# A change to a kernel

A Trainium2 kernel in raw Bass. Each change is traced through the code before it is run; then its result is given, and at the end why.

## The kernel

This version passes the check below. Parts that the changes do not touch are left out, as marked.

~~~python
from contextlib import ExitStack
import concourse.bass as bass
from concourse import mybir
ALU = mybir.AluOpType
ACT = mybir.ActivationFunctionType
AX = mybir.AxisListType
F32 = mybir.dt.float32
F16 = mybir.dt.float16
BF16 = mybir.dt.bfloat16
U8 = mybir.dt.uint8
U32 = mybir.dt.uint32
P = 128
B, S, D = 4, 256, 128
I = S // P
NT = B * I
# ... lines 16 to 28 left out
KT = 2 * S // P
HP2 = H2 // 2
# ... lines 31 to 59 left out
def weight_chunks(m, d):
# ... lines 61 to 70 left out
    for c in range(E3 // 2):
        out.append((d.w2[2 * c:2 * c + 2, :, :].rearrange("e (f p) n -> p (e f) n", p=P), 2 * FT * D,
# ... lines 73 to 80 left out
def build(nc, x, ctx_in, mask, g_x, g_f, w_i, b_i, w_f, b_f, ln_w, Wq0, Wkv0, Ws, Wd, Wo0,
          gm, bm, gl, bl, Wq1, Wk1, Wv1, Wo1, gate_w, w1, b1, w2, b2, out):
    with ExitStack() as stack:
# ... lines 84 to 86 left out
        def share(arena, words, *parts):
            area = stack.enter_context(nc.sbuf_tensor(arena, [P, words], F32))
            views = []
            for at, shape, dt in parts:
                n = 1
                for k in shape:
                    n *= k
                used = n if dt == F32 else n // 2
                assert at + used <= words, arena
                v = area[:, at:at + used]
                if dt != F32:
                    v = v.bitcast(dt)
                if len(shape) > 1:
                    names = "abcd"[:len(shape)]
                    v = v.rearrange("p (%s) -> p %s" % (" ".join(names), " ".join(names)), **dict(zip(names, shape)))
                views.append(v)
            return views
# ... lines 104 to 107 left out
        bk = [banks[:, i, :] for i in range(8)]
# ... lines 109 to 121 left out
        m.iota_h = sb("iota_h", [P, SLOT_CHUNK], F16)
        m.identh, m.trih, m.onesh, m.b2h, m.b2l = (sb(n, [P, P], F16) for n in ("identh", "trih", "onesh", "b2h", "b2l"))
        m.wi_row = sb("wi_row", [NH0, 3 * D])
        m.wf_row = sb("wf_row", [NH0, 3 * D])
# ... lines 126 to 129 left out
        m.lnw = sb("lnw", [P, D])
# ... lines 131 to 139 left out
        m.wo0 = sb("wo0", [P, 3, D])
        m.wo1 = sb("wo1", [P, HP2, D])
# ... lines 142 to 144 left out
        m.b2 = sb("b2", [E3, D])
        m.stage, m.hot = share("stage", N_STAGE * STAGE, (0, (N_STAGE, STAGE), F32), (0, (2, NT - I, SLOT_CHUNK), F16))
        m.wq1h, m.wq1l, m.wk1h, m.wk1l, m.wv1h, m.wv1l = (
            sb(n, [P, INNER], F16) for n in ("wq1h", "wq1l", "wk1h", "wk1l", "wv1h", "wv1l"))
        NQ, NW = H1 * E1 * DH1, E3 * FF // 2
        m.wq0h, m.wq0l, m.wkv0h, m.wkv0l, m.w1h, m.w1l, m.w2h, m.w2l = share("weights", 4 * NW,
              (0, (NQ,), F16), (NQ // 2, (NQ,), F16), (NQ, (2 * NQ,), F16), (2 * NQ, (2 * NQ,), F16),
              (0, (E3, FF), F16), (NW, (E3, FF), F16), (2 * NW, (E3, FT, D), F16), (3 * NW, (E3, FT, D), F16))
        NV = KT * H2 * (DH2 + 1) // 2
        HALVES_AT = I * M_ROWS + 5 * W0
        m.prod, m.acc, m.v2h, m.v2l, m.ao, m.hTh, m.hTl, m.hf, m.ohT, *work_early = share("work", 16 * HD1,
              (0, (2, E1, HD1), F32), (2 * E1 * HD1, (3, I, HD1), F32),
              (0, (KT, H2, DH2 + 1), F16), (NV, (KT, H2, DH2 + 1), F16), (2 * NV, (I, INNER), F32),
              (0, (HRING, FT, P), F16), (HRING * FT * P // 2, (HRING, FT, P), F16), (HRING * FT * P, (HRING, FT, P), F32),
              (2 * NV + I * INNER, (ORING, (NT - I) * P), F16),
              (0, (I, M_ROWS), F32), (I * M_ROWS, (W0,), F32), (I * M_ROWS + W0, (2, W0), F32), (I * M_ROWS + 3 * W0, (3, W0), BF16),
              *((HALVES_AT + k * NT * P // 2, (NT, P), F16) for k in range(4)))
        m.xnT, m.cT, m.vx, m.ho, m.aoT, m.xdT = share("work0", 3 * NT * P + NT * NH0,
              (0, (NT, P), F32), (NT * P, (NT, P), F32), (2 * NT * P, (NT, NH0, DH0 + 1), F32),
              (0, (I, HD1), F32), (0, (I, HP2, P), F32),
              (2 * NT * P, (NT, P), F32))
        m.xt = sb("xt", [P, NT, D])
        m.ct = sb("ct", [P, NT, D])
        m.st = sb("st", [P, NT, 6])
        m.mv = sb("mv", [P, NT, 2])
        m.rs = sb("rs", [P, NT])
        m.st2 = sb("st2", [P, NT, 6])
        m.mv2 = sb("mv2", [P, NT, 2])
# ... lines 173 to 178 stand in the diff
            sb(n, [P, I, B, NH0]) for n in ("ig", "fg", "tmp_a", "tmp_b", "logf", "Ft", "at", "mlog", "en"))
        m.a3, m.M16, m.M_rest, m.Mp, m.xTh, m.xTl, m.cTh, m.cTl = work_early
        m.M16, m.M_rest, m.Mp = (a[0:M_ROWS] for a in (m.M16, m.M_rest, m.Mp))
        m.M3 = sb("M3", [M_ROWS, W0], BF16)
        m.sel3 = sb("sel3", [M_ROWS, PART_AT], BF16)
        m.Dm = sb("Dm", [P, 2, W0])
        m.C = sb("C", [P, 2, W0])
        m.absc, m.nrm, m.rn, m.s32, m.v32, m.r32 = (
            sb(n, [P, I * NH0]) for n in ("absc", "nrm", "rn", "s32", "v32", "r32"))
        m.hh = sb("hh", [P, I * NH0, DH0])
        m.hc = sb("hc", [P, I * NH0, DH0])
        m.sq = sb("sq", [P, I * NH0, DH0])
        m.sg = sb("sg", [P, I, 2 * G1])
        m.cmp = sb("cmp", [P, I * 2 * H1, E1, E1 - 1], BF16)
        m.cnt = sb("cnt", [P, I * 2 * G1])
# ... lines 194 to 201 stand in the diff
              *((k * NT1, (4, S), F16) for k in range(4)),
              *((4 * NT1 + k * NV1, (I, H1, DH1 + 1), F16) for k in range(2)),
              *((PT_AT + k * 512, (2, 4, P), F16) for k in range(2)),
              *((k * KT * 512, (2, KT, 512), F16) for k in range(2)),
              *(((2 * SLOTS[0] * g + k * SLOTS[g]) // 2, (SLOTS[g],), F16) for g in range(2) for k in range(2)))
        m.xsh, m.xsl = slots_T[0::2], slots_T[1::2]
        m.den = sb("den", [P, 8])
        m.z = sb("z", [P, I, E1 * DH1])
        m.zT = sb("zT", [P, 3, P])
        m.xT32 = sb("xT32", [P, I, P])
        m.n2 = sb("n2", [P, I, D])
        m.q2h = sb("q2h", [P, 4, S], F16)
        m.q2l = sb("q2l", [P, 4, S], F16)
        m.k2h = sb("k2h", [P, 2, 2 * S], F16)
        m.k2l = sb("k2l", [P, 2, 2 * S], F16)
        m.nmax = sb("nmax", [P, 2, I, 2], BF16)
        m.lg = sb("lg", [P, NT, E3])
        m.m8 = sb("m8", [P, NT, 8])
        m.ix8 = sb("ix8", [P, NT, 8], U32)
        m.ixf = sb("ixf", [P, NT])
        m.lgm = sb("lgm", [P, NT, E3])
        m.ex8 = sb("ex8", [P, NT, E3])
        m.sum8 = sb("sum8", [P, NT])
        m.wmax = sb("wmax", [P, NT])
        m.oh8 = sb("oh8", [P, NT + 2, E3], F16)
        m.over = sb("over", [P, E3, E3])
        m.nt8, m.cum8, m.base8 = (sb(n, [P, E3]) for n in ("nt8", "cum8", "base8"))
        m.place = sb("place", [P, NT - I, E3])
        m.slot = sb("slot", [P, NT])
        m.slot16 = sb("slot16", [P, NT], F16)
        m.srow = sb("srow", [P, NT * P], F16)
# ... lines 233 to 235 left out
        m.sel8 = sb("sel8", [P, N_TILES], F16)
        m.yh = sb("yh", [P, YRING, D], F16)
        m.yl = sb("yl", [P, YRING, D], F16)
# ... lines 239 to 335 left out
        s.c_pj_free = sem("c_pj_free")
# ... lines 337 to 339 left out
        s.c_P_lo = sem("c_P_lo")
        s.c_exp_done = sem("c_exp_done")
        s.c_O_ready = sem("c_O_ready")
        s.c_O_free = sem("c_O_free")
# ... lines 344 to 346 left out
        s.x3_var = sem("x3_var")
        s.x3_rstd = sem("x3_rstd")
# ... lines 349 to 410 left out
        def pe_b(pe, turn, between):
# ... lines 412 to 446 left out
            def step(b, h, more):
# ... lines 448 to 471 left out
                if 1 <= h <= H1:
# ... lines 473 to 475 left out
                    for i in range(I):
                        for j in range(I):
                            ins = turn(bank[:, (j * I + i) * P:(j * I + i + 1) * P], m.Pr[:, g % 2, i * S + j * P:i * S + (j + 1) * P])
# ... lines 479 to 493 left out
            def project_z(b, i):
                pe.wait_ge(s.zT_copied, b * I + (i + 1))
                for c in range(3):
                    w = min(P, E1 * DH1 - c * P)
                    ins = pe.matmul(bank_pj[i][:, 3 * P:3 * P + D], m.zT[0:w, c, :], m.wo0[0:w, c, :], start=(c == 0), stop=(c == 2))
# ... lines 499 to 547 left out
        def act_b(act):
# ... lines 549 to 559 left out
            def step(b, h, more):
# ... lines 561 to 565 left out
                if h < H1:
                    act.wait_ge(s.nm_ready, b * H1 + (h + 1 + RING))
                    act.wait_ge(s.T_ready, b * T1 + (4 + h - 1))
                    for i in range(I):
                        ins = act.activation(m.Pr[:, h % 2, i * S:(i + 1) * S], bank_S[h % 2][:, i * S:(i + 1) * S], ACT.Exp,
# ... lines 571 to 603 left out
        def latent_high(act, b):
            act.wait_ge(s.lat_ready, b + 1)
            act.activation(m.kvTh[:, b, S:2 * S], m.ct[:, b * I:(b + 1) * I, :].rearrange("p i c -> p (i c)"), ACT.Copy).then_inc(s.lat_hi, 1)
        def latent_stats(dve, stats, batches, k):
# ... lines 608 to 613 left out
            stats(lambda t: src[:, tiles[t], :], len(tiles), m.st, m.mv, s.x2_var)
        def latent_norm(dve, batches, k):
# ... lines 616 to 619 left out
            for t in range(len(tiles)):
                ins = dve.tensor_scalar(m.ct[:, tiles[t], :], src[:, tiles[t], :], m.mv[:, t, 0:1], m.rs[:, t:t + 1], ALU.subtract, ALU.mult)
# ... lines 622 to 625 left out
        def latent_low(dve, b, bank):
# ... lines 627 to 629 left out
            dve.tensor_tensor(m.kvTl[:, b, S:2 * S], lat, m.kvTh[:, b, S:2 * S], ALU.subtract).then_inc(s.lat_lo, 1)
        def dve_b(dve, ch, stats, between):
# ... lines 632 to 699 left out
            def add_x2(b, i):
                dve.wait_ge(s.wo_ready, b * I + (i + 1 + 1))
                xi = m.xt[:, b * I + i, :]
                dve.scalar_tensor_tensor(xi, bank_pj[i][:, 3 * P:3 * P + D], m.gf[:, 0:1], xi, ALU.mult, ALU.add).then_inc(s.x2_ready, 1)
# ... lines 704 to 751 left out
        def pool_b(pool, ch, rstd, split):
# ... lines 753 to 768 left out
            def latent_rstd(k):
                n = (B - 1) * I if k < 2 else I
                rstd(k + 1, m.mv[:, 0:n, 1], m.rs[:, 0:n], s.x2_var, s.x2_rstd)
            def attend(b, more):
                if more:
                    for k in range(SUMS):
                        sums(b + 1, k)
                else:
                    for k in range(2):
                        latent_rstd(k)
                        split(N_W1 + 2 + k)
                for i in range(I if more else 1):
                    pool.wait_ge(s.z_ready, b * I + (i + 1))
                    t = m.prod[:, i, :, :].rearrange("p e (h c) -> p e h c", h=H1)
                    ch.link(pool.tensor_tensor(t[:, :, 0:4, :], t[:, :, 0:4, :], t[:, :, 4:8, :], ALU.add))
                    ch.link(pool.tensor_tensor(t[:, :, 0:2, :], t[:, :, 0:2, :], t[:, :, 2:4, :], ALU.add))
                    pool.tensor_tensor(m.z[:, i, :].rearrange("p (e c) -> p e c", e=E1), t[:, :, 0, :], t[:, :, 1, :], ALU.add).then_inc(s.z_sum, 1)
                    pool.wait_ge(s.z_sum, b * I + (i + 1))
                    pool.sem_inc(s.prod_free, 1)
            for k in range(SUMS):
                sums(0, k)
            with pool.Fori(0, B - 1) as b:
                ch.loop(b, POOL_STEPS_B)
                attend(b, True)
            ch.end_loop(B - 1)
            for n in range(N_W0, N_W1 + 2):
                if n == N_W1:
                    pool.wait_ge(s.pj_ready, B * X1)
                split(n)
            attend(B - 1, False)
            return latent_rstd
        HALF = NT // 2
        STEPS_C = B * HP2
# ... lines 802 to 807 stand in the diff
        def c_jobs(t):
            b, n = divmod(t, HP2)
            nb, nn = divmod(t + 2, HP2)
            later = nb < B
            jobs = {}
            if n % 2 == 0 and later:
                jobs["c"] = ("q", nb, nn)
            elif n in (1, 3) and b >= 1:
                jobs["c"] = ("ao", b - 1, n // 2, 1)
            elif t == 3:
                jobs["c"] = ("lat", B - 1)
            elif n in (5, 7):
                jobs["c"] = ("ao", b, n // 2 - 2, 0)
            if later:
                jobs["f"] = ("k", nb, nn)
            if n == 0:
                jobs["h"] = ("v", b, KT - 1, 0)
            elif n <= KT:
# ... lines 826 to 832 stand in the diff
        AFTER = [("ao", B - 1, i, 1) for i in range(I)]
        job_no, hi_no, k_no, v_no = {}, {}, {}, {}
        ordered = [((-1, p), j) for p, j in enumerate(BEFORE)]
        for t in range(STEPS_C):
            ordered += [((t, p), j) for p, j in c_jobs(t).items()]
        ordered += [((STEPS_C, p), j) for p, j in enumerate(AFTER)]
        for place, j in ordered:
            hi_no[place] = sum(1 for p in job_no if dict(ordered)[p][0] not in ("ao", "lat"))
            job_no[place] = len(job_no)
            if j[0] == "k":
                k_no[j[1] * HP2 + j[2]] = job_no[place]
            if j[0] == "v":
                v_no[j[1] * 2 + j[3]] = job_no[place]
        PJ, PJ_HI = 3 * HP2, 3 * HP2 - 2 * I
        for t in range(SPLIT_AT, STEPS_C - HP2 - 3):
            assert all(job_no[t + HP2, p] == job_no[t, p] + PJ and hi_no[t + HP2, p] == hi_no[t, p] + PJ_HI for p in "cfh")
        N_JOBS = len(job_no)
        PAIRS, EXPS = 2 * HP2, 3 * HP2
        def three(pe, o, ah, al, bh, bl):
            pe.matmul(o, ah, bh, start=True, stop=False)
            pe.matmul(o, ah, bl, start=False, stop=False)
            return pe.matmul(o, al, bh, start=False, stop=True)
        def pe_c(pe, turn):
            pe.wait_ge(s.T_free, B * T1 + RING)
            pe.wait_ge(s.O_free, B * O1 + RING)
            pe.wait_ge(s.x2_ready, I + B * I)
            pe.wait_ge(s.lat_lo, B - 1)
            for n in range(N_W0, N_W1):
                pe.wait_ge(s.w_split, n + 1)
            pe.wait_ge(s.kv_free, 2)
            def job(it, place, j):
                n = job_no[place]
                if n >= 2:
                    pe.wait_ge(s.c_pj_free, it * PJ + (n - 1))
                bank, kind = bank_pj2[n % 2], j[0]
                if kind == "v":
# ... lines 869 to 872 left out
                    ins = three(pe, bank[:, :], m.kvTh[:, it + b, r], m.kvTl[:, it + b, r], m.wv1h[:, w], m.wv1l[:, w])
                elif kind == "k":
# ... lines 875 to 877 left out
                    ins = three(pe, bank[:, :], m.wk1h[:, w], m.wk1l[:, w], m.kvTh[:, it + b, :], m.kvTl[:, it + b, :])
                elif kind == "q":
                    _, b, hp = j
                    lat = slice(S, 2 * S)
                    for k in range(2):
                        w = slice((hp + k) * P, (hp + k + 1) * P)
                        ins = three(pe, bank[:, k * S:(k + 1) * S], m.wq1h[:, w], m.wq1l[:, w],
                                    m.kvTh[:, it + b, lat], m.kvTl[:, it + b, lat])
                elif kind == "ao":
                    _, b, i, half = j
                    pe.wait_ge(s.c_O_free, it * HP2 + (b * HP2 + 4 * half + 4))
# ... lines 889 to 903 left out
            def row_max(it, p, i):
                if i == 0:
                    pe.wait_ge(s.c_pj_free, it * PJ + (k_no[p] + 1))
                    if p >= 3:
                        pe.wait_ge(s.c_O_free, it * HP2 + (p - 2))
# ... lines 909 to 916 left out
            def scores_T(it, p, half):
                if p >= 1:
                    pe.wait_ge(s.c_exp_done, it * EXPS + (3 * (p - 1) + 2 + half))
# ... lines 920 to 938 left out
            def values(it, p, t):
                pe.wait_ge(s.c_P_lo, it * EXPS + (3 * p + 3))
                if t < STEPS_C - 1:
                    pe.wait_ge(s.c_max_done, it * PAIRS + (2 * t + 4))
                else:
                    pe.wait_ge(s.c_O_free, p)
                if p % 4 == 0:
                    pe.wait_ge(s.c_pj_free, it * PJ + (v_no[p // 4] + 1))
                for u in range(4):
                    o = bank_out[:, u * (DH2 + 1):(u + 1) * (DH2 + 1)]
                    head = 2 * (p % HP2) + u // 2
                    for kt in range(KT):
                        ph, pl = (x[:, p % 2, kt, u * P:(u + 1) * P] for x in (m.Ph, m.Pl))
                        vh, vl = (v[:, kt, head, :] for v in (m.v2h, m.v2l))
                        pe.matmul(o, ph, vh, start=(kt == 0), stop=False)
                        pe.matmul(o, ph, vl, start=False, stop=False)
                        ins = pe.matmul(o, pl, vh, start=False, stop=(kt == KT - 1))
                ins.then_inc(s.c_O_ready, 1)
            def project_ao(it, i, done, bank):
                pe.wait_ge(s.c_pj_free, it * PJ + (done + 1))
                for c in range(HP2):
                    ins = pe.matmul(bank[:, 0:D], m.aoT[:, i, c, :], m.wo1[:, c, :], start=(c == 0), stop=(c == HP2 - 1))
                ins.then_inc(s.c_wo_ready, 1)
            def step(it, t):
                jobs, b, n = c_jobs(t), t // HP2, t % HP2
                scores_T(it, t, 0)
                if t + 1 < STEPS_C:
                    row_max(it, t + 1, 0)
# ... lines 967 to 972 stand in the diff
                less_max(it, t, 1)
                for place in "fh":
                    if place in jobs:
                        job(it, (t, place), jobs[place])
                if t >= 1:
                    values(it, t - 1, t)
                if b >= 1 and n in (2, 4):
                    project_ao(it, n // 2 - 1, job_no[t - 1, "c"], bank_wo)
            for p, j in enumerate(BEFORE):
                job(0, (-1, p), j)
                if p == 2:
                    row_max(0, 0, 0)
                if p == 3:
                    row_max(0, 0, 1)
            for t in range(SPLIT_AT):
                step(0, t)
            for it in range(B - 1):
                for t in range(SPLIT_AT, SPLIT_AT + HP2):
# ... lines 991 to 1009 stand in the diff
            turn_tiles(bk[4], NEW_TILES).then_inc(s.xd_new, 1)
            dispatch(pe, 2)
            experts = load_experts(pe, mybir.EngineType.PE, 0)
            pe.wait_ge(s.xd_copied, 1)
            logits(pe, 1)
            dispatch(pe, 3)
            return experts
        def act_c(act):
            act.wait_ge(s.maskb_ready, 1)
            act.wait_ge(s.v2_ones, 1)
            def high_norm(bank, tiles, done):
                w = (tiles[1] - tiles[0]) * P
                act.activation(m.xdT[:, slice(*tiles), :].rearrange("p t c -> p (t c)"), bank[:, 0:w], ACT.Copy).then_inc(done, 1)
            def high(it, place, j):
                n, kind = job_no[place], j[0]
                if kind == "lat":
                    latent_high(act, j[1])
                if kind in ("ao", "lat"):
                    return
                act.wait_ge(s.c_pj_ready, it * PJ + (n + 1))
                bank = bank_pj2[n % 2]
                if kind == "norm":
                    high_norm(bank, NORM_TILES[j[1]], s.c_pj_hi)
                    return
                if kind == "v":
                    dst, src = m.v2h[:, j[2], j[3] * 8:j[3] * 8 + 8, 0:DH2], heads2(bank[:, :])
                elif kind == "k":
                    dst, src = m.k2h[:, j[2] % 2, :], bank[:, :]
# ... lines 1038 to 1040 left out
            def exps(it, p, r, between=None):
                act.wait_ge(s.c_S_ready, it * PAIRS + (2 * p + r // 2 + 1))
                if p >= 1:
                    act.wait_ge(s.c_P_lo, it * EXPS + (3 * (p - 1) + r + 1))
                if r == 0 and p % HP2 == 0:
                    act.wait_ge(s.maskbias_ready, it + (p // HP2 + 1))
                if r < 2:
                    src, bias = banks[:, 2:4, r * S:(r + 1) * S], m.maskbias[:, r:r + 1]
                    hi, full = (a.rearrange("p (h c) -> p h c", h=2) for a in (m.Ph[:, p % 2, r, :], m.Pf[:, r, :]))
                else:
                    src, bias = banks[:, 4:6, :].rearrange("p h (k c) -> p h k c", k=2), 0.0
                    hi, full = (a.rearrange("p k (h c) -> p h k c", h=2) for a in (m.Ph[:, p % 2, 2:4, :], m.Pf[:, 2:4, :]))
# ... lines 1053 to 1055 left out
                act.activation(hi, src, ACT.Exp, scale=DH2 ** -0.5, bias=bias).then_inc(s.c_exp_done, 1)
            def step(it, t):
# ... lines 1058 to 1063 left out
                if t % HP2 == HP2 - 1 and t + 1 < STEPS_C:
                    act.wait_ge(s.c_exp_done, it * EXPS + (3 * t + 2))
                    settle(act, s.settled_act)
                    take_bias(it + (t // HP2 + 1))
# ... lines 1068 to 1075 left out
            for t in range(SPLIT_AT):
                step(0, t)
            for it in range(B - 1):
                for t in range(SPLIT_AT, SPLIT_AT + HP2):
                    step(it, t)
            for t in range(STEPS_C - HP2 + SPLIT_AT, STEPS_C):
# ... lines 1082 to 1091 left out
            high_norm(bk[4], NEW_TILES, s.xd_copied)
# ... lines 1093 to 1095 left out
        def dve_c(dve, ch, stats):
# ... lines 1097 to 1099 left out
            def norm_stats(tiles):
                stats(lambda t: m.xt[:, tiles[0] + t, :], tiles[1] - tiles[0], m.st, m.mv, s.x3_var)
            def norm(k, tiles):
                dve.wait_ge(s.x3_var, k)
                dve.wait_ge(s.x3_rstd, k)
                for t in range(*tiles):
                    c = t - tiles[0]
                    ins = dve.tensor_scalar(m.ct[:, t, :], m.xt[:, t, :], m.mv[:, c, 0:1], m.rs[:, c:c + 1], ALU.subtract, ALU.mult)
                ins.then_inc(s.x3n_ready, 1)
            def low(it, place, j):
                n, kind = job_no[place], j[0]
# ... lines 1111 to 1117 left out
                elif kind == "lat":
                    latent_low(dve, j[1], bank)
                    dve.wait_ge(s.lat_lo, j[1] + 1)
                    dve.sem_inc(s.c_pj_free, 1)
                    return
                elif kind == "norm":
                    dve.wait_ge(s.c_pj_free, n)
                    dve.sem_inc(s.c_pj_free, 1)
# ... lines 1126 to 1134 left out
                ins.then_inc(s.c_pj_free, 1)
            def take_max(it, p, i):
                dve.wait_ge(s.c_M_ready, it * PAIRS + (2 * p + i + 1))
                dve.tensor_reduce(m.nmax[:, p % 2, i, :], banks[:, 6:8, :], AX.X, ALU.max, negate=True).then_inc(s.c_max_done, 1)
            def valid_keys(b):
                dve.wait_ge(s.lat_lo, b + 1)
                for kv in (m.kvTh, m.kvTl):
                    ins = dve.copy_predicated(kv[:, b, 0:S], m.masked[:, b, :], kv[:, b, S:S + 1].to_broadcast([P, S]))
                ins.then_inc(s.keys_ready, 1)
            def add_x3(it, b, i, bank):
                dve.wait_ge(s.c_wo_ready, it * I + (b * I + i + 1))
                xi = m.xt[:, it * I + (b * I + i), :]
                return dve.scalar_tensor_tensor(xi, bank[:, 0:D], m.gx[:, 1:2], xi, ALU.mult, ALU.add)
            def take_out(it, p):
                dve.wait_ge(s.c_O_ready, it * HP2 + (p + 1))
                O = bank_out[:, 0:4 * (DH2 + 1)].rearrange("p (h i c) -> p h i c", h=2, i=I)
                den = m.den[:, 4 * (p % 2):4 * (p % 2) + 4]
                ch.link(dve.reciprocal(den.rearrange("p (h i) -> p h i", h=2), O[:, :, :, DH2]))
                at = p % HP2 * P
                dst = m.ao[:, :, at:at + P].rearrange("p i (h c) -> p h i c", h=2)
                return dve.tensor_tensor(dst, O[:, :, :, 0:DH2], den.rearrange("p (h i) -> p h i", h=2).unsqueeze(3).to_broadcast([P, 2, I, DH2]), ALU.mult)
            def step(it, t):
                jobs, b, n = c_jobs(t), t // HP2, t % HP2
                more = t + 1 < STEPS_C
                if more:
                    take_max(it, t + 1, 0)
                if "c" in jobs:
                    low(it, (t, "c"), jobs["c"])
                if more:
# ... lines 1164 to 1169 stand in the diff
                        ins = add_x3(it, b - 1, n // 2 - 1, bank_wo)
                    ins.then_inc(s.c_O_free, 1)
                if "h" in jobs:
                    low(it, (t, "h"), jobs["h"])
            valid_keys(0)
            for p, j in enumerate(BEFORE):
                low(0, (-1, p), j)
                if p == 2:
                    take_max(0, 0, 0)
                if p == 3:
                    take_max(0, 0, 1)
            for t in range(SPLIT_AT):
                step(0, t)
                if t < 3:
                    if t > 0:
                        latent_norm(dve, [B - 1], 1 + t)
                    if t < 2:
                        latent_stats(dve, stats, [B - 1], 2 + t)
                        valid_keys(1 + t)
                if t == 3:
                    valid_keys(B - 1)
            for it in range(B - 1):
# ... lines 1192 to 1218 stand in the diff
            route(dve, ch, 1)
        def pool_c(pool, ch, rstd, split, latent_rstd):
            pool.wait_ge(s.z_last, 1)
            pool.memset(m.v2h[:, :, :, DH2], 1.0)
            pool.memset(m.v2l[:, :, :, DH2], 0.0).then_inc(s.v2_ones, 1)
            for n in range(N_W1 + N_EARLY, N_WALL):
                split(n)
            def low_exps(it, p):
                for r in range(3):
                    kts = slice(r, r + 1) if r < 2 else slice(2, 4)
                    pool.wait_ge(s.c_exp_done, it * EXPS + (3 * p + r + 1))
                    pool.tensor_tensor(m.Pl[:, p % 2, kts, :], m.Pf[:, kts, :], m.Ph[:, p % 2, kts, :], ALU.subtract).then_inc(s.c_P_lo, 1)
            for t in range(SPLIT_AT):
                low_exps(0, t)
                if t < 2:
                    latent_rstd(2 + t)
            for it in range(B - 1):
                for t in range(SPLIT_AT, SPLIT_AT + HP2):
                    low_exps(it, t)
                    if it == 1 and t == SPLIT_AT:
                        counters(pool, ch)
                    if it == 1 and t == SPLIT_AT + 2:
# ... lines 1241 to 1254 stand in the diff
        def counters(pool, ch):
            pool.iota(m.iota_i[:, :], pattern=[[1, SLOT_CHUNK]], base=0, channel_multiplier=0)
            ch.link(pool.iota(m.iota_ip[:, :], pattern=[[0, 1]], base=0, channel_multiplier=1))
            pool.tensor_copy(m.iota_h[:, :], m.iota_i[:, :])
            pool.tensor_copy(m.iota_p[:, :], m.iota_ip[:, :])
            ch.link(pool.tensor_copy(m.iota_f[:, :], m.iota_i[:, 0:2 * E3]))
            pool.tensor_scalar(m.iota_tile[:, :], m.iota_f[:, 0:E3], float(P), 0.0, ALU.mult, ALU.add).then_inc(s.d_const, 1)
        def matrices(pool, ch):
            pool.memset(m.oh8[:, :, :], 0.0)
            pool.memset(m.onesh[:, :], 1.0)
            pool.memset(m.identh[:, :], 0.0)
            pool.memset(m.trih[:, :], 1.0)
            pool.memset(m.b2h[:, :], 0.0)
            ch.link(pool.memset(m.b2l[:, :], 0.0))
            pool.affine_select(out=m.identh[:, :], in_=m.identh[:, :], compare_op=ALU.not_equal, fill=1.0, base=0,
                               pattern=[[-1, P]], channel_multiplier=1)
            pool.affine_select(out=m.trih[:, :], in_=m.trih[:, :], compare_op=ALU.is_ge, fill=0.0, base=0,
                               pattern=[[1, P]], channel_multiplier=-1)
            ch.link(pool.tensor_scalar(m.b2h[0:E3, :], m.b2[:, :], 1.0, 0.0, ALU.mult, ALU.add))
# ... lines 1274 to 1281 stand in the diff
        def logits(pe, g):
            lo, hi = ROUTED[g]
            for t in range(lo, hi):
                ins = pe.matmul(LOGIT_BANK[g][:, (t - lo) * E3:(t - lo + 1) * E3], m.xdT[:, t, :], m.gate[:, :], start=True, stop=True)
            ins.then_inc(s.rt_ready, 1)
        def ranks(pe, g):
            lo, hi = ROUTED[g]
            n, bank = hi - lo, RANK_BANK[g]
            pe.wait_ge(s.oh_ready, g + 1)
            oh = m.oh8[:, OH_AT[g]:OH_AT[g] + n + 1, :]
            pe.matmul(bank[:, 0:(n + 1) * E3], m.trih[:, :], oh.rearrange("p t e -> p (t e)"), start=True, stop=False)
            for t in range(n):
                ins = pe.matmul(bank[:, (t + 1) * E3:(n + 1) * E3].rearrange("p (t e) -> p t e", e=E3), m.onesh[:, :],
                                oh[:, t:t + 1, :].to_broadcast([P, n - t, E3]), start=False, stop=(t == n - 1))
            ins.then_inc(s.rank_ready, 1)
        def row_piece(k):
            return ((0, 4, bk[4]), (4, NT - I, bk[5]), (NT - I, NT, bk[5]))[k]
        def slot_rows(pe, g):
            pe.wait_ge(s.slot_ready, g + 1)
            for k in ((0, 1), (2,))[g]:
                lo, hi, bank = row_piece(k)
                for t in range(lo, hi):
                    ins = pe.matmul(bank[:, (t - lo) * P:(t - lo + 1) * P], m.slot16[:, t:t + 1].to_broadcast([P, P]), m.identh[:, :],
                                    start=True, stop=True)
                ins.then_inc(s.srow_ready, 1)
        def dispatch(pe, n):
            g, at, w = SLOT_CHUNKS[n]
            lo, hi = ROUTED[g]
            pe.wait_ge(s.xtok_ready, g + 1)
            pe.wait_ge(s.hot_ready, n + 1)
            if n >= 2:
                pe.wait_ge(s.xs_lo, n - 1)
            if n == FIRST_CHUNK[1]:
                pe.wait_ge(s.srow_copied, 3)
            for t in range(lo, hi):
                hot = m.hot[:, n % 2, t - lo, 0:w]
                pe.matmul(CHUNK_BANK[n][:, 0:w], m.xtokh[:, t, :], hot, start=(t == lo), stop=False)
                ins = pe.matmul(CHUNK_BANK[n][:, 0:w], m.xtokl[:, t, :], hot, start=False, stop=(t == hi - 1))
            ins.then_inc(s.disp_ready, 1)
        def load_experts(eng, kind, g):
            eng.wait_ge(s.texp_ready, g + 1)
            lo, out = sum(TILES[:g]), []
            for at in range(lo, lo + TILES[g], LOAD):
                hi = min(at + LOAD, lo + TILES[g])
                out += nc.values_load_multi_w_load_instructions(m.texp[0:1, at:hi], engines=[kind], min_val=0, max_val=E3 - 1,
                                                                skip_runtime_bounds_check_because="places() bounds it by E3 - 1, and it counts, so it is not negative")[1]
            return out
        def hidden(pe, n, e, between=None):
            g, j = SLOT_TILES[n]
            if n == 0:
                pe.wait_ge(s.c_pj_free, N_JOBS)
# ... lines 1333 to 1346 left out
        def outputs(pe, n, e, between=None):
# ... lines 1348 to 1352 left out
            o = bank_y[n % 2][:, 0:D]
# ... lines 1354 to 1365 left out
        def sum_bank(g, t):
            return (bk[6 + t // 4] if g == 0 else bk[4])[:, t % 4 * P:t % 4 * P + D]
# ... lines 1368 to 1385 left out
        def pe_d(pe, turn, experts):
            for n in range(2):
                hidden(pe, n, experts[n])
            for n in range(ALL):
# ... lines 1390 to 1397 left out
                if n == RANKS_AT:
                    ranks(pe, 1)
                if n == ROWS_AT:
                    slot_rows(pe, 1)
                for c in range(FIRST_CHUNK[1], len(SLOT_CHUNKS)):
                    if n == DISPATCH_AT + c - FIRST_CHUNK[1]:
                        dispatch(pe, c)
# ... lines 1405 to 1425 left out
        def y_high(act, n):
# ... lines 1427 to 1429 left out
            act.activation(m.yh[:, n % YRING, :], bank_y[n % 2][:, 0:D], ACT.Copy).then_inc(s.y_hi, 1)
# ... lines 1431 to 1452 left out
        def route(dve, ch, g):
            lo, hi = ROUTED[g]
            n, tiles = hi - lo, slice(lo, hi)
            dve.wait_ge(s.d_const, 2)
            dve.wait_ge(s.rt_ready, g + 1)
            ch.link(dve.tensor_copy(m.lg[:, tiles, :].rearrange("p t e -> p (t e)"), LOGIT_BANK[g][:, 0:n * E3]))
            for t in range(lo, hi):
                ins = dve.max(m.m8[:, t, :], m.lg[:, t, :])
            ch.link(ins)
            for t in range(lo, hi):
                ins = dve.max_index(m.ix8[:, t, :], m.m8[:, t, :], m.lg[:, t, :])
            ch.link(ins)
            ch.link(dve.tensor_copy(m.ixf[:, tiles], m.ix8[:, tiles, 0]))
            dve.tensor_tensor(m.oh8[:, OH_AT[g]:OH_AT[g] + n, :], m.iota_f[:, 0:E3].unsqueeze(1).to_broadcast([P, n, E3]),
                              wide(m.ixf[:, tiles], E3), ALU.is_equal).then_inc(s.oh_ready, 1)
            dve.tensor_tensor(m.lgm[:, tiles, :], m.lg[:, tiles, :], m.m8[:, tiles, 0:1].to_broadcast([P, n, E3]), ALU.subtract).then_inc(s.rt_nmax, 1)
        def places(dve, ch, g):
            lo, hi = ROUTED[g]
            n, J, tiles = hi - lo, TILES[g], slice(lo, hi)
            at = sum(TILES[:g])
            rank = RANK_BANK[g][:, 0:(n + 1) * E3].rearrange("p (t e) -> p t e", e=E3)
            dve.wait_ge(s.rank_ready, g + 1)
            dve.wait_ge(s.oh_ready, g + 1)
            ch.link(dve.tensor_tensor(m.over[:, :, 0:n], wide(rank[:, n, :], n), m.iota_tile[:, 0:n].unsqueeze(1).to_broadcast([P, E3, n]), ALU.is_gt))
            ch.link(dve.tensor_reduce(m.nt8[:, :], m.over[:, :, 0:n], AX.X, ALU.add))
            ch.link(dve.tensor_tensor_scan(m.cum8[:, :], m.ones[:, 0:E3], m.nt8[:, :], 0.0, ALU.mult, ALU.add))
            ch.link(dve.tensor_tensor(m.base8[:, :], m.cum8[:, :], m.nt8[:, :], ALU.subtract))
            place = m.place[:, 0:n, :]
            ch.link(dve.scalar_tensor_tensor(place, m.base8[:, :].unsqueeze(1).to_broadcast([P, n, E3]), float(P), rank[:, 0:n, :], ALU.mult, ALU.add))
            ch.link(dve.scalar_tensor_tensor(place, place, -1.0, m.oh8[:, OH_AT[g]:OH_AT[g] + n, :], ALU.add, ALU.mult))
            ch.link(dve.tensor_reduce(m.slot[:, tiles], place, AX.X, ALU.add))
            dve.tensor_copy(m.slot16[:, tiles], m.slot[:, tiles]).then_inc(s.slot_ready, 1)
            past = m.past[:, 0:J, :]
            ch.link(dve.tensor_tensor(past, wide(m.iota_f[:, 0:J], E3), m.cum8[:, :].unsqueeze(1).to_broadcast([P, J, E3]), ALU.is_ge))
            te = m.te[:, at:at + J]
            ch.link(dve.tensor_reduce(te, past, AX.X, ALU.add))
            ch.link(dve.tensor_scalar(te, te, float(E3 - 1), None, ALU.min))
            dve.tensor_scalar(m.sel8[:, at:at + J], te, m.iota_p[:, 0:1], None, ALU.is_equal)
            dve.tensor_copy(m.texp[:, at:at + J], te).then_inc(s.texp_ready, 1)
        def one_hot(dve, n):
            g, at, w = SLOT_CHUNKS[n]
            lo, hi = ROUTED[g]
            if n == 0:
                dve.wait_ge(s.w_split, N_WALL)
            if n >= 2:
                dve.wait_ge(s.disp_ready, n - 1)
            for t in range(lo, hi):
                ins = dve.tensor_scalar(m.hot[:, n % 2, t - lo, 0:w], m.iota_h[:, 0:w], float(at), m.slot[:, t:t + 1], ALU.add, ALU.is_equal)
            ins.then_inc(s.hot_ready, 1)
        def slots_low(dve, n):
            g, at, w = SLOT_CHUNKS[n]
            dve.wait_ge(s.xs_hi, n + 1)
            dve.tensor_tensor(m.xsl[g][:, at:at + w], CHUNK_BANK[n][:, 0:w], m.xsh[g][:, at:at + w], ALU.subtract).then_inc(s.xs_lo, 1)
# ... lines 1506 to 1517 left out
        def y_low(dve, n):
            dve.wait_ge(s.y_hi, n + 1)
            dve.tensor_tensor(m.yl[:, n % YRING, :], bank_y[n % 2][:, 0:D], m.yh[:, n % YRING, :], ALU.subtract).then_inc(s.y_lo, 1)
# ... lines 1521 to 1532 left out
        def dve_d(dve, ch):
            back_rows(dve, 0)
            for n in range(ALL):
# ... lines 1536 to 1540 left out
                if n == PLACES_AT:
                    places(dve, ch, 1)
                if n == HOT_AT:
                    one_hot(dve, FIRST_CHUNK[1])
                    one_hot(dve, FIRST_CHUNK[1] + 1)
                for c in range(FIRST_CHUNK[1], len(SLOT_CHUNKS)):
                    if n == SLOTS_AT + c - FIRST_CHUNK[1]:
                        slots_low(dve, c)
                        if c == FIRST_CHUNK[1]:
                            one_hot(dve, c + 2)
# ... lines 1551 to 1597 left out
        def _(act):
# ... lines 1599 to 1613 left out
            for j in range(2):
                act.wait_ge(s.cn_T, j + 1)
                act.activation(m.sm[:, j, :], bk[j][:, :], ACT.Identity, scale=m.cols[:, 0:1], bias=m.cols[:, 1:2]).then_inc(s.kv_f, 1)
# ... lines 1617 to 1667 left out
        def _(pool):
# ... lines 1669 to 1679 left out
            def rstd(k, src, dst, ready, done, n=None):
                pool.wait_ge(ready, k)
                settle(pool, s.settled_pool)
                ch.link(pool.tensor_scalar(dst, src, 1.0, EPS, ALU.mult, ALU.add))
                pool.tensor_tensor(dst, dst, m.mhalf[:, 0:dst.shape[1]], ALU.pow).then_inc(done, 1)
            rstd(1, m.mv[:, :, 1], m.rs[:, :], s.x_var, s.x_rstd)
# ... lines 1686 to 1699 left out
            rstd(2, m.mv2[:, :, 1], m.rs2[:, :], s.x_var, s.x_rstd)
# ... lines 1701 to 1711 left out
            for j in range(2):
                pool.wait_ge(s.kv_f, j + 1)
                src = m.sm[:, j, :].rearrange("p (b c) -> p b c", b=2)
                hi, lo = m.kvTh[:, 2 * j:2 * j + 2, 0:S], m.kvTl[:, 2 * j:2 * j + 2, 0:S]
# ... lines 1716 to 1719 left out
            for b in range(B):
                rstd(b + 1, m.v32[:, :], m.r32[:, :], s.var0, s.rstd0)
                rstd(b + 1, m.mv[:, 0:I, 1], m.rs[:, 0:I], s.x1_var, s.x1_rstd)
# ... lines 1723 to 1729 left out
            latent_rstd = pool_b(pool, ch, rstd, split)
            pool_c(pool, ch, rstd, split, latent_rstd)
            pool_d(pool)
        @block.tensor
        def _(pe):
# ... lines 1735 to 1743 left out
            for c in range(3):
                for g, row in enumerate((m.wi_row, m.wf_row)):
                    t = turn(bk[7][:, c * 8 + 4 * g:c * 8 + 4 * g + 4], row[:, c * D:(c + 1) * D])
# ... lines 1747 to 1753 left out
            for t in range(NT):
                pe.wait_ge(s.xn_ready, t + 1)
                ins = turn(bk[t // 4][:, t % 4 * P:(t % 4 + 1) * P], m.xn[:, t, :])
# ... lines 1757 to 1764 left out
            for t in range(NT):
                ins = turn(bk[t // 4][:, t % 4 * P:(t % 4 + 1) * P], m.xn[:, t, :])
# ... lines 1767 to 1853 left out
        def _(dve):
            ch = Chain(dve, s.dve_chain)
            def stats(src, n, st, mv, done):
# ... lines 1857 to 1861 left out
                for t in range(n):
                    ins = dve.bn_aggr(mv[:, t, :], st[:, t, :])
                ins.then_inc(done, 1)
            dve.wait_ge(s.x_in, 16)
            stats(lambda t: m.xt[:, t, :], NT, m.st, m.mv, s.x_var)
# ... lines 1867 to 1871 left out
            for t in range(NT):
                dve.tensor_scalar(m.xn[:, t, :], m.xt[:, t, :], m.mv[:, t, 0:1], m.rs[:, t:t + 1], ALU.subtract, ALU.mult).then_inc(s.xn_ready, 1)
# ... lines 1874 to 1878 left out
            for t in range(NT):
                ins = dve.tensor_scalar(m.xn[:, t, :], m.ct[:, t, :], m.mv2[:, t, 0:1], m.rs2[:, t:t + 1], ALU.subtract, ALU.mult)
# ... lines 1881 to 1948 left out
            def finish2(b):
# ... lines 1950 to 1952 left out
                ch.link(dve.tensor_tensor(y, y, m.lnw[:, :].unsqueeze(1).to_broadcast([P, I, D]), ALU.mult))
                xb = m.xt[:, I * b:I * b + I, :]
                ch.link(dve.tensor_tensor(xb, xb, y, ALU.add))
                stats(lambda t: m.xt[:, I * b + t, :], I, m.st, m.mv, s.x1_var)
            def finish3(b):
# ... lines 1958 to 1961 left out
                for i in range(I):
                    ins = dve.tensor_scalar(m.n2[:, i, :], m.xt[:, I * b + i, :], m.mv[:, i, 0:1], m.rs[:, i:i + 1], ALU.subtract, ALU.mult)
# ... lines 1964 to 2018 left out
OUTS = [((B, S, D), "float32")]
# ... lines 2020 to 2034 left out
~~~

## The check

Each version is built for the chip and then run in the instruction-level simulator with its race detector on. The run must end, and the outputs must be finite and agree with the reference within bounds. A version can fail by a data race, a semaphore race, a deadlock, NaN or inf, wrong values, a read of memory that it has not written, or a refusal by the build. The simulator fills memory that was never written with NaN and refuses most reads of bytes that still belong to an earlier tile.

## Change 1, to the kernel above

~~~diff
--- before.py
+++ after.py
@@ -173,6 +173,7 @@
         m.rs2 = sb("rs2", [P, NT])
         m.kvTh = sb("kvTh", [P, B, 2 * S], F16)
         m.kvTl = sb("kvTl", [P, B, 2 * S], F16)
+        m.xtokh, m.xtokl = (a[:, 0:2, :].rearrange("p b c -> p (b c)").rearrange("p (t c) -> p t c", c=P) for a in (m.kvTh, m.kvTl))
         m.xbTh = sb("xbTh", [P, NT, P], F16)
         m.xbTl = sb("xbTl", [P, NT, P], F16)
         m.ig, m.fg, m.tmp_a, m.tmp_b, m.logf, m.Ft, m.at, m.mlog, m.en = (
@@ -194,8 +195,8 @@
         m.topm = sb("topm", [P, NT, 2 * G1])
         m.gatev = sb("gatev", [P, NT, 2 * G1])
         m.nm = sb("nm", [P, 4, 2])
-        m.xn, m.Pr, m.sm, m.Pf, m.xtokh, m.xtokl = share("work1", 2 * NT * D, (0, (NT, D), F32), (0, (2, 512), F32),
-              (NT * D, (2, 512), F32), (0, (KT, 512), F32), (0, (NT, P), F16), (NT * P // 2, (NT, P), F16))
+        m.xn, m.Pr, m.sm, m.Pf = share("work1", 2 * NT * D, (0, (NT, D), F32), (0, (2, 512), F32),
+              (NT * D, (2, 512), F32), (0, (KT, 512), F32))
         NT1, NV1 = 4 * S // 2, I * H1 * (DH1 + 1) // 2
         PT_AT = 4 * NT1 + 2 * NV1
         m.qTh, m.qTl, m.kTh, m.kTl, m.v1h, m.v1l, m.PTh, m.PTl, m.Ph, m.Pl, *slots_T = share("attn", PT_AT + 2 * 512,
@@ -802,6 +803,7 @@
         SPLIT_AT = 5
         NORM_TILES = [(0, HALF), (HALF, NT - I)]
         OLD_TILES, NEW_TILES = (0, NT - I), (NT - I, NT)
+        NORM_AT = STEPS_C - 2
         bank_pj2, bank_kq, bank_rm = bk[0:2], bk[2:6], bk[6:8]
         bank_out, bank_wo = bk[6], bk[7]
         heads2 = lambda a: a.rearrange("p (h c) -> p h c", h=H2 // 2)
@@ -826,7 +828,7 @@
                 jobs["h"] = ("v", b, n - 1, 1)
             elif b + 1 < B:
                 jobs["h"] = ("v", b + 1, n - KT - 1, 0)
-            if t == STEPS_C - 1:
+            if t == NORM_AT:
                 jobs["f"], jobs["h"] = ("norm", 0), ("norm", 1)
             return jobs
         BEFORE = [("q", 0, 0), ("v", 0, I, 0), ("k", 0, 0), ("k", 0, 1)] + [("v", 0, a, 0) for a in range(I)]
@@ -967,6 +969,9 @@
                 less_max(it, t, 0)
                 if "c" in jobs:
                     job(it, (t, "c"), jobs["c"])
+                if t == STEPS_C - 1:
+                    pe.wait_ge(s.c_pj_free, job_no[NORM_AT, "h"] + 1)
+                    logits(pe, 0)
                 scores_T(it, t, 1)
                 if t + 1 < STEPS_C:
                     row_max(it, t + 1, 1)
@@ -991,19 +996,16 @@
                     step(it, t)
             for t in range(STEPS_C - HP2 + SPLIT_AT, STEPS_C):
                 step(0, t)
-            pe.wait_ge(s.c_pj_free, job_no[STEPS_C - 1, "h"] + 1)
-            pe.wait_ge(s.c_exp_done, 3 * STEPS_C)
-            logits(pe, 0)
+            ranks(pe, 0)
             values(0, STEPS_C - 1, STEPS_C)
             for p, j in enumerate(AFTER):
                 job(0, (STEPS_C, p), j)
-            ranks(pe, 0)
+            dispatch(pe, 0)
             for i in range(I):
                 if i == 1:
                     pe.wait_ge(s.c_O_free, STEPS_C)
                 project_ao(0, i, job_no[STEPS_C, i], (bank_wo, bank_out)[i])
             slot_rows(pe, 0)
-            dispatch(pe, 0)
             dispatch(pe, 1)
             pe.wait_ge(s.x3n_ready, 2)
             pe.wait_ge(s.srow_copied, 2)
@@ -1164,6 +1166,8 @@
                     take_max(it, t + 1, 1)
                 if "f" in jobs:
                     low(it, (t, "f"), jobs["f"])
+                if t == STEPS_C - 1:
+                    route(dve, ch, 0)
                 if t >= 1:
                     ins = take_out(it, t - 1)
                     if b >= 1 and n in (2, 4):
@@ -1192,27 +1196,26 @@
                 for t in range(SPLIT_AT, SPLIT_AT + HP2):
                     step(it, t)
             for t in range(STEPS_C - HP2 + SPLIT_AT, STEPS_C):
-                if t == STEPS_C - 1:
+                if t == NORM_AT:
                     norm(1, OLD_TILES)
                 step(0, t)
-                if t == STEPS_C - 3:
+                if t == NORM_AT - 2:
                     dve.wait_ge(s.c_O_free, t)
                     norm_stats(OLD_TILES)
-            route(dve, ch, 0)
+            places(dve, ch, 0)
+            one_hot(dve, 0)
             take_out(0, STEPS_C - 1).then_inc(s.c_O_free, 1)
             for p, j in enumerate(AFTER):
                 low(0, (STEPS_C, p), j)
-            places(dve, ch, 0)
-            one_hot(dve, 0)
+            one_hot(dve, 1)
+            slots_low(dve, 0)
             for i in range(I):
                 ins = add_x3(0, B - 1, i, (bank_wo, bank_out)[i])
             ch.link(ins)
             norm_stats(NEW_TILES)
-            one_hot(dve, 1)
-            slots_low(dve, 0)
-            norm(2, NEW_TILES)
             one_hot(dve, 2)
             slots_low(dve, 1)
+            norm(2, NEW_TILES)
             one_hot(dve, 3)
             slots_low(dve, 2)
             slots_low(dve, 3)
@@ -1241,14 +1244,15 @@
                         matrices(pool, ch)
             for t in range(STEPS_C - HP2 + SPLIT_AT, STEPS_C):
                 low_exps(0, t)
-                if t == STEPS_C - 3:
+                if t == NORM_AT:
+                    token_halves(pool, ch, 0)
+                if t == NORM_AT - 2:
                     rstd(1, m.mv[:, 0:NT - I, 1], m.rs[:, 0:NT - I], s.x3_var, s.x3_rstd)
-            token_halves(pool, ch, 0)
             rstd(2, m.mv[:, 0:I, 1], m.rs[:, 0:I], s.x3_var, s.x3_rstd)
             token_halves(pool, ch, 1)
         FIRST_CHUNK = (0, len([c for c in SLOT_CHUNKS if c[0] == 0]))
         CHUNK_BANK = (bk[2], bk[3], bk[2], bk[3], bk[4], bk[5], bk[4])
-        LOGIT_BANK, RANK_BANK = (bk[4], bk[5]), (bk[5], bk[4])
+        LOGIT_BANK, RANK_BANK = (bk[7][:, 256:512], bk[5]), (bk[7][:, 384:512], bk[4])
         bank_h, bank_y = bk[0:2], bk[2:4]
         OH_AT = (0, NT - I + 1)
         ALL = len(SLOT_TILES)
@@ -1274,8 +1278,6 @@
             pool.tensor_tensor(m.b2l[0:E3, :], m.b2[:, :], m.b2h[0:E3, :], ALU.subtract).then_inc(s.d_const, 1)
         def token_halves(pool, ch, g):
             lo, hi = ROUTED[g]
-            if g == 0:
-                pool.wait_ge(s.c_P_lo, 3 * STEPS_C)
             pool.wait_ge(s.x3n_ready, g + 1)
             ch.link(pool.tensor_scalar(m.xtokh[:, lo:hi, :], m.ct[:, lo:hi, :], 1.0, 0.0, ALU.mult, ALU.add))
             pool.tensor_tensor(m.xtokl[:, lo:hi, :], m.ct[:, lo:hi, :], m.xtokh[:, lo:hi, :], ALU.subtract).then_inc(s.xtok_ready, 1)
~~~

### Trace

1. The diff, hunk by hunk.
 - Hunk 1: `m.xtokh`, `m.xtokl` become views of `kvTh`, `kvTl` for batches 0 and 1.
 - Hunk 2: they leave arena `work1`, whose size stays `2 * NT * D`.
 - Hunk 3: new name `NORM_AT = STEPS_C - 2`.
 - Hunk 4: the two "norm" jobs move from `STEPS_C - 1` to `NORM_AT`.
 - Hunk 5: PE runs `logits(pe, 0)` inside step `STEPS_C - 1`, after a wait on `c_pj_free`.
 - Hunk 6: PE tail: the `c_exp_done` wait is removed; `ranks` comes before the last `values`; `dispatch(pe, 0)` moves up.
 - Hunk 7: DVE runs `route(dve, ch, 0)` inside the last step.
 - Hunk 8: DVE `norm(1, OLD_TILES)` moves to `t == NORM_AT`, `norm_stats(OLD_TILES)` to `t == NORM_AT - 2`; the tail is reordered.
 - Hunk 9: Pool `token_halves(.., 0)` moves to `t == NORM_AT`, `rstd(1, ..)` to `t == NORM_AT - 2`; group 0 logits and ranks use bank 7 columns from 256 and 384.
 - Hunk 10: the `c_P_lo` wait in `token_halves` goes.

2. Constants. `B, S, D = 4, 256, 128`, so I = 2, NT = 8, KT = 4. `HP2 = H2 // 2` and H2 is not printed. A "v" job writes `j[3] * 8:j[3] * 8 + 8` heads for halves 0 and 1, giving 16 heads and HP2 = 8. A second check: `values` reads `v_no[p // 4]` where `p % 4 == 0`, also for p in the last steps below `B * HP2`, and the keys are `j[1] * 2 + j[3]`, 0 to 7. Hence p is at most 31 and HP2 cannot exceed 8. STEPS_C = 32, SPLIT_AT = 5, NORM_AT = 30.

3. New views. `a[:, 0:2, :]` has 2 * 512 = 1024 F16 elements, which equals NT * P = 8 * 128. Could the Pool write destroy live keys? Jobs at t = 29 use `divmod(31, 8)` = batch 3, and from t = 30 `later` is false. Printed reads of batches 0 and 1 belong to far earlier steps. Pool's write waits for `x3n_ready`, which comes from DVE after its step 29. The overlap closes there.

4. Job numbering. At t = 30, b = 3 and n = 6: no "c", since `later` is false and 6 is in neither tuple; no other "f" or "h". The norm jobs take f and h without displacing anything. With N the first number at t = 30, f is N, h is N+1, and the "ao" of t = 31 is N+2. The first AFTER job is N+3, as before. The assert covers t = 5 to 20, comparing up to t + 8 = 28, and is untouched by jobs at 30. The build-time check closes.

5. Bank 7 at t = 31. `row_max(31, 1)` wrote banks 6 and 7 at step 30, and `take_max(31, 1)` reads `banks[:, 6:8, :]`. Is that read over before `logits` writes columns 256 onward? In PE step 30, `values(it, 29, 30)` executes `pe.wait_ge(s.c_max_done, it * PAIRS + (2 * t + 4))` = 64, which counts all 32 pairs times two. That wait precedes step 31 on PE, so it closes. Step 31 has no row_max. `ranks` waits for `oh_ready`, which follows the chained copy out of `LOGIT_BANK`, so DVE's read of bank 7 precedes the next PE write there.

6. Removed wait `c_exp_done, 3 * STEPS_C`. `dispatch(pe, 0)` writes bank 2, which ACT reads in `exps`. The preceding `values(0, 31, 32)` waits `c_P_lo` at 3 * 31 + 3 = 96, and Pool's 96th increment follows its wait for `c_exp_done` 96. The order is preserved.

7. Tail cycle? PE does `ranks`, `values(31)`, AFTER jobs, `dispatch(0)`. DVE does `route`, `take_out(30)`, `places`, `one_hot(0)`, `take_out(31)`. `ranks` needs `oh_ready` 1 from `route`. `values(31)` needs `c_O_free` 31 from `take_out(30)`. AFTER "ao" jobs need `c_O_free` 3 * 8 + 4 + 4 = 32, from `take_out(31)`, which DVE reaches after `rank_ready`. `dispatch(0)` needs `hot_ready` 1, already given. `slots_low(0)` comes on DVE after the AFTER lows. No cycle in this ordering.

8. Who feeds `norm(1, OLD_TILES)`? It starts with `dve.wait_ge(s.x3_var, k)` with k = 1, then `dve.wait_ge(s.x3_rstd, k)`. The increment of `x3_var` comes from `norm_stats`, through `stats(..., s.x3_var)`. Is the call reached at `t == NORM_AT - 2` = 28? The enclosing loop is `for t in range(STEPS_C - HP2 + SPLIT_AT, STEPS_C)` = range(32 - 8 + 5, 32), so its trips are 29, 30, 31.
 - Trip 29: 29 is not 30, `step(0, 29)`, 29 is not 28.
 - Trip 30: `norm(1, OLD_TILES)` waits for `x3_var` >= 1.
 - Trip 31: never reached.
 The old test `STEPS_C - 3` was 29, the first trip. Step 28 now falls in the preceding region, `for it in range(B - 1)` over t = 5 to 12, where it appears as it = 2, t = 12; no `norm_stats` stands there.

9. Could another line supply the count? `norm_stats(NEW_TILES)` also increments `x3_var`, but it stands later on the same DVE stream, behind the blocked wait. Initial and x2 statistics use `s.x_var`, `s.x2_var` and `s.x1_var`. The Pool side has the same miss: `if t == NORM_AT - 2` sits in a loop over 29, 30, 31, so `rstd(1, .., s.x3_var, s.x3_rstd)` is never emitted. Even if `x3_var` were met, `x3_rstd` would have no source ahead of the wait: Pool's remaining `rstd(2, ..)` follows `token_halves(pool, ch, 0)`, which waits for `x3n_ready` 1, and that comes from the same `norm(1, ..)`.

10. Effect on the others. DVE stops before `step(0, 30)`, so `take_max(31, 0)` never runs. PE stops in step 30 at the latest at `values`, needing `c_max_done` 64 while at most 62 is reached. Pool stops at `token_halves`. All are permanent.

11. Anything earlier? Until DVE's step 30, emitted work matches the old order, apart from the missing statistics. The view shapes and bank slices are ordinary: logits need 6 * 8 = 48 columns out of 256 (E3 = 8 assumed, not printed), and ranks 56 out of 128. No printed line is refused or races first.

12. Weighing. The relocated accesses in steps 3 to 7 are ordered. The fault is the index test that no trip of the loop meets, leaving `x3_var` at 0 and DVE waiting for 1. It is certain on every schedule. The forecast is that the kernel hangs just ahead of step 30 of the third phase.

Verdict before the run: it deadlocks (chance of passing: 2 in 100).

### Result

The version deadlocked.

~~~text
DeadlockException: Deadlock detected!
simulate(): machine quiescent with 23 timeline(s) still parked — deadlock:
  core 0 I-1036: parked on SemWait { wait: SyncWait { sync_type: semaphore, id: 198, ant_name: Some("s_c_S_ready"), wait_mode: sem_ge_imm, wait_value: Some(62), wait_reg: None }, receive_overhead_ns: 4 }
  core 0 I-110: parked on SemWait { wait: SyncWait { sync_type: semaphore, id: 237, ant_name: Some("s_x4_ready"), wait_mode: sem_ge_imm, wait_value: Some(6), wait_reg: None }, receive_overhead_ns: 0 }
  core 0 I-12260: parked on SemWait { wait: SyncWait { sync_type: semaphore, id: 208, ant_name: Some("s_x3_var"), wait_mode: sem_ge_imm, wait_value: Some(1), wait_reg: None }, receive_overhead_ns: 11 }
  core 0 I-2503: parked on SemWait { wait: SyncWait { sync_type: semaphore, id: 202, ant_name: Some("s_c_exp_done"), wait_mode: sem_ge_imm, wait_value: Some(93), wait_reg: None }, receive_overhead_ns: 35 }
  core 0 I-7212: parked on SemWait { wait: SyncWait { sync_type: semaphore, id: 200, ant_name: Some("s_c_max_done"), wait_mode: sem_ge_imm, wait_value: Some(63), wait_reg: None }, receive_overhead_ns: 29 }
[cut]
~~~

## Trying a fix

Steps 8 to 10 already found this fault. In the message, `s_x3_var` waiting for 1 is DVE's `norm(1, OLD_TILES)`; the waits for `s_c_max_done` 63, `s_c_S_ready` 62 and `s_c_exp_done` 93 follow from it. Pool's `rstd(1, ..)` has the same unreachable test and needs the same mend.

~~~diff
--- before.py
+++ after.py
@@ -1200,5 +1200,5 @@
                     norm(1, OLD_TILES)
                 step(0, t)
-                if t == NORM_AT - 2:
+                if t == NORM_AT - 1:
                     dve.wait_ge(s.c_O_free, t)
                     norm_stats(OLD_TILES)
@@ -1247,5 +1247,5 @@
                 if t == NORM_AT:
                     token_halves(pool, ch, 0)
-                if t == NORM_AT - 2:
+                if t == NORM_AT - 1:
                     rstd(1, m.mv[:, 0:NT - I, 1], m.rs[:, 0:NT - I], s.x3_var, s.x3_rstd)
             rstd(2, m.mv[:, 0:I, 1], m.rs[:, 0:I], s.x3_var, s.x3_rstd)
~~~

Both tests now hold at trip 29. The last old-tile `add_x3` ran in step 28, and `c_O_free` reaches 29 in step 29. Pool's `rstd` follows `low_exps(0, 29)`, whose scores need no work from DVE's step 30, so the wait for `x3_rstd` ends. The risk lies in the moved tail, which the hang kept from running: bank 7, the `kvTh` views and the left-out ACT order. The printed waits order them, so a pass is likely. Chance of passing: 83 in 100.

The patched version passed the check.

The run confirms the cause: with both tests at trip 29 the waits for `x3_var` and `x3_rstd` end, and the moved tail passes too (the patched version was not run on a chip). The patch cures the fault. It writes no new wait line, but the two branches that are now emitted bring with them DVE's wait for `c_O_free` 29 and Pool's wait for `x3_var` 1. `norm(1, OLD_TILES)` now comes straight after `norm_stats(OLD_TILES)` on DVE, where `step(0, 30)` stood between them before the change. The try said that the printed waits order all three risks it named. That is too much for ACT, whose tail is partly in left-out lines; for that order only the run speaks. No run tested either edit alone.

## Why change 1 failed

The rule comes from the code: an increment behind a build-time index test exists only if some trip of the enclosing loop meets the test. The wait for it stands behind a test of its own, `t == NORM_AT`, which trip 30 meets, so the wait is emitted without the increment. Before the change the test `STEPS_C - 3` gave 29, the first trip, and Pool had the same test. A chip would hang as well (not run): the increment is absent from the program, and the Trainium skill's page on debugging hangs lists unsatisfiable semaphore waits as a cause.

The trace in hindsight. The forecast of a hang was right. Step 8 decided it by writing out range(29, 32) against 28; step 9 ruled out another source. Step 10 is false where it says "Pool stops at `token_halves`": `low_exps(0, 30)` comes first, and Pool parks there on `c_exp_done` 3 * 30 + 2 + 1 = 93. Its limit of 62 for `c_max_done` holds. HP2 = 8 was inferred, and the message's numbers agree with it. E3 = 8 in step 11 was assumed and played no part. The pass of the patched version settles, in the simulator, the doubts on `kvTh`, bank 7 and the tail order.

To carry over. When a step constant moves, list the trips of every loop that tests it or an offset from it, on each engine. A test that no trip meets drops the increment, and the program hangs if the wait for it is still emitted and nothing else supplies the count.
